# A change to a kernel

A Trainium2 kernel in raw Bass. Each change is traced through the code before it is run; then its result is given, and at the end why.

## The inputs

The reference program's inputs, by name, type and shape:

~~~text
x: float32 [32, 32, 256]
ctx_512: float32 [32, 257, 128]
L0_xattn_Wq: float32 [256, 256]
L0_xattn_bq: float32 [256]
L0_xattn_Wk: float32 [128, 256]
L0_xattn_bk: float32 [256]
L0_xattn_Wv: float32 [128, 256]
L0_xattn_bv: float32 [256]
L0_xattn_Wo: float32 [256, 256]
L0_xattn_bo: float32 [256]
L0_attn_gain: float32 []
L0_attn_w_q: float32 [256, 256]
L0_attn_w_k: float32 [256, 256]
L0_attn_w_v: float32 [256, 256]
L0_attn_w_o: float32 [256, 256]
L0_ffn_gate_w: float32 [8, 256]
L0_ffn_beta: float32 [8]
L0_ffn_gate_proj_w: float32 [8, 256, 512]
L0_ffn_up_proj_w: float32 [8, 256, 512]
L0_ffn_down_proj_w: float32 [8, 512, 256]
L0_ffn_shared_gate_w: float32 [1, 256, 512]
L0_ffn_shared_up_w: float32 [1, 256, 512]
L0_ffn_shared_down_w: float32 [1, 512, 256]
~~~

## The kernel

This version passes the check below. Parts that the changes do not touch are left out, as marked.

~~~python
import concourse.bass as bass
from concourse import mybir
from contextlib import ExitStack
F32 = mybir.dt.float32
F32R = mybir.dt.float32r
F16 = mybir.dt.float16
I32 = mybir.dt.int32
U32 = mybir.dt.uint32
ALU = mybir.AluOpType
ACT = mybir.ActivationFunctionType
AX = mybir.AxisListType
B, S, E = 32, 32, 256
LK, C = 257, 128
H, D = 16, 16
NE, M = 8, 512
P = 128
TOK = B * S
NT = TOK // P
SPT = P // S
G = 4
UW = 65
VP = 66
# ... lines 23 to 29 left out
VW = S + 1
EARLY = 6
# ... lines 32 to 37 stand in the diff
        def sb(name, shape, dt=F32, stack=ctx):
            return stack.enter_context(nc.sbuf_tensor(name, shape, dt))
# ... lines 40 to 42 left out
        bank = [quad[:, i, :] for i in range(4)] + [ctx.enter_context(nc.psum_tensor(f"bank{i}", [P, 512], F32)) for i in range(4, 8)]
        ident = sb("ident", [P, P])
        ident16 = sb("ident16", [P, P], F16)
# ... lines 46 to 56 left out
        xn = xrows[:, :, 0:E]
        pad_row = sb("pad_row", [P, RW])
        xnT = sb("xnT", [P, 2, TOK])
# ... lines 60 to 63 left out
        wq = sb("wq", [P, 2, E])
        wk = sb("wk", [P, E])
        wv = sb("wv", [P, E])
        wo = sb("wo", [P, 2, E])
        bqkv = sb("bqkv", [P, 3, 2])
        mask4 = sb("mask4", [P, 4])
        bo = sb("bo", [P, E])
# ... lines 71 to 74 left out
        sa = ExitStack()
        vT = sb("vT", [P, 2, B, VW], F32, sa)
# ... lines 77 to 81 left out
        qk = sb("qk", [P, NT, 512], F32, sa)
        wraw = qk[:, 0:4, :].rearrange("p w (o n) -> p w o n", o=2)
        wsq = qk[:, 4:8, :].rearrange("p w (o n) -> p w o n", o=2)
        prob = [sb(f"prob{i}", [P, G, LK], F32, sa) for i in range(4)]
        cTs = sb("cT", [P, 8 * LK], F32, sa)
        cT = [cTs[:, 4 * LK * i:4 * LK * (i + 1)].rearrange("p (b n) -> p b n", b=4) for i in range(2)]
        oT = cTs[:, 0:2 * TOK].rearrange("p (h n) -> p h n", h=2)
# ... lines 89 to 100 stand in the diff
        cat = [sb(f"cat{i}", [P, E], F32, sa) for i in range(2)]
        ccT = [sb(f"ccT{i}", [P, 2, P], F32, sa) for i in range(2)]
        clT = sb("clT", [P, B], F32, sa)
        clb = sb("clb", [P, B, S], F32, sa)
        bo_f = sb("bo_f", [P, E], F32, sa)
        wss = sb("wss", [P, 4, 2], F32, sa)
        wsc = sb("wsc", [P, 4, 2], F32, sa)
# ... lines 108 to 127 left out
        before = sb("before", [P, NE, NT + 1], F32, sc)
# ... lines 129 to 144 left out
        def s_(names):
            return [sem(n) for n in names.split()]
        ld_x, ld_w, ld_m, ld_b, ld_s, ld_e, ld_d, xs_pad = s_("ld_x ld_w ld_m ld_b ld_s ld_e ld_d xs_pad")
        ld_x0, ld_q, ld_k, ld_v, ld_g = s_("ld_x0 ld_q ld_k ld_v ld_g")
        ld_c = s_("ld_c0 ld_c1")
        pool_k, pool_c, dve_c, act_c = s_("pool_k pool_c dve_c act_c")
        ln_rows, vt_ones = s_("ln_rows vt_ones")
        n2_stat, n2_dev, n2_rows, N2_ps, n2_out = s_("n2_stat n2_dev n2_rows N2_ps n2_out")
        n3_stat, n3_dev, n3_rows, N3_ps, n3_out = s_("n3_stat n3_dev n3_rows N3_ps n3_out")
        res_bias = sem("res_bias")
        id_ok, mask_ok, id16_ok, cl_ok, v_ones = s_("id_ok mask_ok id16_ok cl_ok v_ones")
        ln1_stat, ln1_dev = s_("ln1_stat ln1_dev")
        w4_sq, w4_rt, w4_n, w4_ps, w4_ok = s_("w4_sq w4_rt w4_n w4_ps w4_ok")
# ... lines 158 to 164 stand in the diff
        QK_ps, qk_out, sq_ok, ss_ok, rt_ok, VT_ps, vt_out = s_("QK_ps qk_out sq_ok ss_ok rt_ok VT_ps vt_out")
        qn_ok, SB_ps, exb, far_ok, OB_ps, o_out, W2_ps, x3_ok = s_("qn_ok SB_ps exb far_ok OB_ps o_out W2_ps x3_ok")
        LG_ps, both_ok, RK_ps, gl_ok, ge_ok, te_ok, slot_ok, scat = s_("LG_ps both_ok RK_ps gl_ok ge_ok te_ok slot_ok scat")
        row_in = s_("row_in0 row_in1 row_in2 row_in3")
        g_hit, g_sel, added, info_ok = s_("g_hit g_sel added info_ok")
        XT_ps, xt_out, G_ps, GU_ps, silu_ok, hid_ok, HT_ps, ht_out, Y_ps, y_out = s_("XT_ps xt_out G_ps GU_ps silu_ok hid_ok HT_ps ht_out Y_ps y_out")
# ... lines 171 to 174 left out
        def diag(t):
            return wide[t % 2][:, :].rearrange("p (h c) -> p h c", h=4)[:, :, 0:4 * UW].rearrange("p h (g c) -> p g h c", c=UW)[:, :, :, 0:D]
        def sums(t):
            rows = wide[t % 2][:, 0:4 * WW].rearrange("p (h c) -> p h c", h=4)
            return rows[:, :, 0:4 * UW].rearrange("p h (g c) -> p g h c", c=UW)[:, :, :, UW - 1], rows[:, :, 4 * UW:WW].rearrange("p h g -> p g h")
# ... lines 180 to 187 stand in the diff
            return slice(2 * p * P, (2 * p + 2) * P)
        def qk_bank(t):
# ... lines 190 to 192 left out
        with nc.Block() as block:
            @block.sync
            def _(sp):
                def context(g):
                    sp.dma_start(cT[g % 2][:, :, :], a["ctxT"][g]).then_inc(ld_c[g % 2], 16)
                sp.dma_start(x[:, 0:1, :], x_rows[:, 0:1, :]).then_inc(ld_x0, 16)
                sp.dma_start(wk[:, :], a["L0_xattn_Wk"]).then_inc(ld_k, 16)
                sp.dma_start(bqkv[:, :, :], a["bqkv"]).then_inc(ld_k, 16)
                context(0)
                sp.dma_start(wq[:, :, :], a["L0_xattn_Wq"].rearrange("(k p) n -> p k n", p=P)).then_inc(ld_q, 16)
                sp.dma_start(wv[:, :], a["L0_xattn_Wv"]).then_inc(ld_v, 16)
                sp.dma_start(x[:, 1:8, :], x_rows[:, 1:8, :]).then_inc(ld_x, 16)
                context(1)
                sp.dma_start(wo[:, :, :], a["L0_xattn_Wo"].rearrange("(k p) n -> p k n", p=P)).then_inc(ld_w, 16)
                sp.dma_start(clT[:, :], a["clT"]).then_inc(ld_g, 16)
# ... lines 208 to 215 stand in the diff
                    sp.wait_ge(p_last, n + 1)
                    for h in range(4):
                        sp.dma_start(wide[t % 2][32 * j:32 * j + 32, h * WW:(h + 1) * WW], un[j][32 * h:32 * h + 32, :]).then_inc(ud[j], 16)
                    if j == 1 and t + 2 < NT:
                        sp.wait_ge(V_ps, 4 * t + 4)
                        context(t + 2)
                    if n == 3:
                        sp.wait_ge(pool_k, 3)
                        sp.dma_start(xs_dram.rearrange("(j p) e -> p j e", p=P),
                                     pad_row[:, :].rearrange("p (a e) -> p a e", a=1).to_broadcast([P, TILES, RW])).then_inc(xs_pad, 16)
                sp.wait_ge(WO_ps, NT)
                sp.dma_start(sgu[:, 0, :, :], a["L0_ffn_shared_gate_w"].rearrange("a (k p) m -> p (a k) m", p=P)).then_inc(ld_s, 16)
                sp.dma_start(sgu[:, 1, :, :], a["L0_ffn_shared_up_w"].rearrange("a (k p) m -> p (a k) m", p=P)).then_inc(ld_s, 16)
                sp.dma_start(sdn[:, :, :], a["L0_ffn_shared_down_w"].rearrange("a (k p) n -> p (a k) n", p=P)).then_inc(ld_s, 16)
                for e in range(NE):
                    sp.dma_start(wgu[:, e, 0, :, :], a["L0_ffn_gate_proj_w"][e].rearrange("(k p) m -> p k m", p=P)).then_inc(ld_e, 16)
                    sp.dma_start(wgu[:, e, 1, :, :], a["L0_ffn_up_proj_w"][e].rearrange("(k p) m -> p k m", p=P)).then_inc(ld_e, 16)
                sp.wait_ge(W2_ps, NT)
                for e in range(NE):
                    sp.dma_start(wdn[:, e, :, :], a["L0_ffn_down_proj_w"][e].rearrange("(k p) n -> p k n", p=P)).then_inc(ld_d, 16)
                def rows_in(n):
                    sp.dma_start(xrow[n % NR][:, :], xs_dram[n * P:(n + 1) * P, :]).then_inc(row_in[n % NR], 16)
                for t in range(NT):
                    sp.wait_ge(y_out, t + 1)
                    sp.dma_start(out_rows[:, t, :], acc[:, t, :]).then_inc(stored, 16)
                    if t == NT // 2:
                        sp.wait_ge(scat, 16 * 2 * NT)
                        for n in range(NR):
                            rows_in(n)
                for n in range(NR, TILES):
                    sp.wait_ge(XT_ps, n - NR + 1)
                    sp.wait_ge(g_hit, n - NR + 1)
                    sp.wait_ge(added, 16 * (n - NR + 1))
                    rows_in(n)
                sp.wait_ge(added, 16 * TILES)
                sp.wait_ge(stored, 16 * NT)
            @block.gpsimd
            def _(pool):
# ... lines 254 to 258 left out
                link(pool.memset(ident[:, :], 0.0))
                pool.affine_select(out=ident[:, :], in_=ident[:, :], compare_op=ALU.not_equal, fill=1.0,
# ... lines 261 to 263 left out
                link(pool.affine_select(out=head_mask[:, :, :], in_=head_mask[:, :, :], compare_op=ALU.is_ge, fill=0.0,
                                        base=0, pattern=[[-16, 8], [0, 16]], channel_multiplier=1))
# ... lines 266 to 272 stand in the diff
                    link(pool.memset(ap[:, :], v))
                pool.memset(vT[:, :, :, S:VW], 1.0).then_inc(vt_ones, 1)
# ... lines 275 to 277 left out
                pool.dma_start(bo[:, :], a["L0_xattn_bo"].partition_broadcast(P)).then_inc(ld_b, 16)
# ... lines 279 to 284 left out
                def masked_q(t):
                    pool.wait_ge(q_out, t + 1)
                    wait(pool, S_ps, 8 * (t - 1))
                    for f in range(2):
                        pool.tensor_tensor(out=qm[t % 2][:, f, :, :, :],
                                           in0=q_sb[t % 2][:, f, :].rearrange("p (b a q) -> p b a q", a=1, q=S).to_broadcast([P, 4, 4, S]),
                                           in1=mask4[:, :].rearrange("p (a h b) -> p a h b", a=1, b=1).to_broadcast([P, 4, 4, S]),
                                           op=ALU.mult).then_inc(qm_ok, 1)
# ... lines 293 to 321 stand in the diff
                            for o in range(2):
                                pool.tensor_scalar(out=wraw[:, w, o, :], in0=wraw[:, w, o, :], scalar1=wsc[:, w, o:o + 1], scalar2=1.0,
# ... lines 324 to 334 left out
                    if n == 3:
                        pool.wait_ge(bo_ok, 1)
# ... lines 337 to 348 left out
                for n in range(TILES):
                    pool.wait_ge(y_out, NT + n + 1)
                    wait(pool, added, 16 * n)
                    pool.indirect_dma_start(out, bass.IndirectOffsetOnAxis(ap=xrow[n % NR][:, E:E + 1].bitcast(I32), axis=0),
                                            yrow[n % 2][:, :], None, compute_op=ALU.add).then_inc(added, 16)
            @block.scalar
            def _(act):
                def copy(o, i):
                    return act.activation(o, i, ACT.Copy)
# ... lines 358 to 361 left out
                def n2_out_(p):
                    act.wait_ge(N2_ps, p + 1)
                    copy(xnT[:, :, pair(p)], bank[6][:, :].rearrange("p (k n) -> p k n", k=2)).then_inc(n2_out, 1)
                def n3_out_(p):
                    act.wait_ge(N3_ps, p + 1)
                    copy(xnT[:, :, pair(p)], bank[2 + p % 2][:, :].rearrange("p (k n) -> p k n", k=2)).then_inc(n3_out, 1)
                def qk_out_(t):
                    act.wait_ge(QK_ps, t + 1)
                    wait(act, ss_ok, t - 1)
                    act.activation(sq[t % 2][:, :], qk_bank(t)[:, :], ACT.Square).then_inc(sq_ok, 1)
                    copy(qk[:, t, :], qk_bank(t)[:, :]).then_inc(qk_out, 1)
                def vt_out_(p):
                    act.wait_ge(VT_ps, p + 1)
                    copy(vT[:, :, 8 * p:8 * p + 8, 0:S], vt_bank(p)[:, :].rearrange("p (h b s) -> p h b s", h=2, b=8)).then_inc(vt_out, 1)
# ... lines 376 to 378 left out
                def weights_(t):
                    act.wait_ge(SB_ps, t + 1)
                    if t == 0:
                        act.wait_ge(p_los, 2 * B)
                        act.wait_ge(p_last, B)
                    elif t >= 4:
                        act.wait_ge(OB_ps, t - 3)
                    act.activation(prob[t % 4][:, :, 0:256], quad[:, :, 0:256], ACT.Exp, bias=shift_c[:, 0:1]).then_inc(exb, 1)
# ... lines 387 to 389 left out
                def k_out(m, f):
                    act.wait_ge((K0_ps, K1_ps)[f], m + 1)
                    wait(act, S_ps, 2 * (m - 3) + f + 1)
# ... lines 393 to 406 stand in the diff
                        wait(act, p_los, 2 * (m - 3))
                        wait(act, p_last, m - 3)
                    for g in (2 * h, 2 * h + 1):
                        act.activation(prob[m % 4][:, g, :], quad[:, g, 0:LK], ACT.Exp, bias=negmax[m % 4][:, g:g + 1]).then_inc(exps, 1)
                def u_out_(n):
# ... lines 412 to 427 stand in the diff
                k_out(0, 0)
                k_out(0, 1)
                lnt_out_(0)
                v_hi_(0)
                k_out(1, 0)
                k_out(1, 1)
                v_hi_(1)
                first_norm(1, slice(1, NT))
                exp_(0, 0)
# ... lines 437 to 450 stand in the diff
                    if n in (0, 1):
                        for w in (2 * n, 2 * n + 1):
                            for o in range(2):
                                act.activation(wsq[:, w, o, :], wraw[:, w, o, :], ACT.Square, accum_out=wss[:, w, o:o + 1]).then_inc(w4_sq, 1)
# ... lines 455 to 467 stand in the diff
                        n2_out_(0)
                qk_out_(0)
# ... lines 470 to 500 left out
                def silu(q):
                    s = q % 2
                    act.wait_ge(G_ps, q + 1)
                    wait(act, hid_ok, q - 1)
                    act.activation(sg[s][:, :], bank[2 * s][:, :], ACT.Silu).then_inc(silu_ok, 1)
                def hidden(q):
                    act.wait_ge(HT_ps, q + 1)
                    wait(act, Y_ps, q - 1)
                    copy(hT[q % 2][:, :, :], bank[5][:, :].rearrange("p (k n) -> p k n", k=4)).then_inc(ht_out, 1)
# ... lines 510 to 520 left out
            def _(dve):
# ... lines 522 to 526 left out
                def tt(o, i0, i1, op):
                    return dve.tensor_tensor(out=o, in0=i0, in1=i1, op=op)
# ... lines 529 to 536 left out
                    dve.wait_ge(ln1_dev, i + 1)
                    link(dve.reciprocal(ln_rs[:, span], ln_rs[:, span]))
# ... lines 539 to 562 stand in the diff
                    total, plast = sums(t)
                    link(tt(den[t % 2][:, :, :], total, plast, ALU.add))
# ... lines 565 to 571 stand in the diff
                    dve.wait_ge(vl_out, t + 1)
                    dve.wait_ge(den_ok, t + 1)
                    link(tt(c4, c4, diag(t), ALU.add))
                    tt(c4, c4, den[t % 2][:, :, :].rearrange("p g (h a) -> p g h a", a=1).to_broadcast([P, G, 4, D]), ALU.mult).then_inc(cat_ok, 1)
# ... lines 576 to 582 stand in the diff
                def first_rows(t):
                    dve.tensor_scalar(out=xn[:, t, :], in0=x[:, t, :], scalar1=ln_mv[:, t, 0:1], scalar2=ln_rs[:, t:t + 1],
                                      op0=ALU.subtract, op1=ALU.mult).then_inc(ln_rows, 1)
# ... lines 586 to 594 left out
                def norm_rows(t, signal):
                    dve.tensor_scalar(out=xn[:, t, :], in0=x[:, t, :], scalar1=ln_mv[:, t, 0:1], scalar2=ln_rs[:, t:t + 1],
                                      op0=ALU.subtract, op1=ALU.mult).then_inc(signal, 1)
                def ss_(t):
                    dve.wait_ge(sq_ok, t + 1)
                    dve.tensor_reduce(ss[:, t, :], sq[t % 2][:, :].rearrange("p (h d) -> p h d", d=D), axis=AX.X, op=ALU.add).then_inc(ss_ok, 1)
                def scales(g):
                    r = rn[:, 4 * g:4 * g + 4, :]
                    dve.wait_ge(rt_ok, g + 1)
                    link(dve.tensor_scalar(out=r, in0=r, scalar1=D ** -0.5, scalar2=MP_EPS, op0=ALU.mult, op1=ALU.add))
                    link(dve.reciprocal(r, r))
                    link(dve.scalar_tensor_tensor(out=rw[:, 4 * g:4 * g + 4, :], in0=r[:, :, 0:H], scalar=S ** -0.5, in1=r[:, :, H:2 * H],
                                                  op0=ALU.mult, op1=ALU.mult))
                def qn_(t):
                    dve.wait_ge(qk_out, t + 1)
                    tt(heads(qk[:, t, 0:E]), heads(qk[:, t, 0:E]), rw[:, t, :].rearrange("p (h a) -> p h a", a=1).to_broadcast([P, H, D]),
# ... lines 611 to 617 stand in the diff
                def x3_(t):
                    dve.wait_ge(W2_ps, t + 1)
                    link(tt(xn[:, t, :], xn[:, t, :], bank[6 + t % 2][:, 0:E], ALU.add))
                    dve.scalar_tensor_tensor(out=x[:, t, :], in0=xn[:, t, :], scalar=MP_MIX, in1=x[:, t, :], op0=ALU.mult,
                                             op1=ALU.add).then_inc(x3_ok, 1)
# ... lines 623 to 632 left out
                dve.tensor_copy(ident16[:, :], ident[:, :]).then_inc(id16_ok, 1)
                dve.wait_ge(ld_k, 32)
                q_out_(0)
                v_lo_(0)
                dve.wait_ge(ld_x, 16)
                first_stats(range(1, NT))
                v_lo_(1)
                max_(0, 0)
# ... lines 641 to 672 stand in the diff
                        link(dve.reciprocal(wsc[:, :, :], wsc[:, :, :]))
# ... lines 674 to 772 left out
                tt(both[:, :, :], oh[:, 0, :, :], oh[:, 1, :, :], ALU.add).then_inc(both_ok, 1)
# ... lines 774 to 776 left out
                dve.tensor_reduce(gate[:, :, :], tmp[:, :, :, :], axis=AX.X, op=ALU.add).then_inc(gl_ok, 1)
# ... lines 778 to 807 left out
                def up(q):
# ... lines 809 to 811 left out
                    wait(dve, HT_ps, q - 1)
                    tt(hid[s][:, :], sg[s][:, :], bank[2 * s + 1][:, :], ALU.mult).then_inc(hid_ok, 1)
                def xt_(k):
# ... lines 815 to 820 left out
                    dve.tensor_reduce(gsel[k % NR][:, :], ghit[k % 2][:, :], axis=AX.X, op=ALU.add).then_inc(g_sel, 1)
                def y_(q):
                    s = q % 2
                    dve.wait_ge(Y_ps, q + 1)
                    if q < NT:
                        tt(acc[:, q, :], x[:, q, :], bank[6 + s][:, 0:E], ALU.add).then_inc(y_out, 1)
                    else:
                        k = q - NT
                        wait(dve, added, 16 * (k - 1))
# ... lines 830 to 847 left out
            def _(pe):
                def mm(o, l, r, first=True, last=True):
                    return pe.matmul(o, l, r, start=first, stop=last)
                def k_(m, f):
# ... lines 852 to 873 stand in the diff
                    pe.wait_ge((k0_out, k1_out)[h], m + 1)
                    if j == 0:
                        pe.wait_ge(qm_ok, 2 * t + h + 1)
                    if m > 0:
                        pe.wait_ge(exps, 4 * (m - 1) + 2 * h + 2)
                    for r in range(2):
# ... lines 880 to 920 stand in the diff
                    pe.wait_ge(w4_n, 8)
                    for w in range(2):
                        for o in range(2):
                            last = pe.transpose(bank[4][:, w * E + o * P:w * E + (o + 1) * P], wraw[:, 2 * half + w, o, k * P:(k + 1) * P], ident[:, :])
# ... lines 925 to 959 stand in the diff
                            last = pe.transpose(dst[:, (2 * k + i) * P:(2 * k + i + 1) * P], xn[:, 2 * p + i, k * P:(k + 1) * P], ident[:, :])
                    return last
                def n2_(p):
                    pe.wait_ge(n2_rows, 2 * p + 2)
                    if p == 0:
                        pe.wait_ge(v_los, B)
# ... lines 966 to 968 left out
                def qk_(t):
                    pe.wait_ge(n2_out, t // 2 + 1)
                    if t < 3:
                        pe.wait_ge(exps, 4 * B)
# ... lines 973 to 986 left out
                def sb_(t):
# ... lines 988 to 994 left out
                    for h in range(2):
                        for b in range(4):
                            rows = slice(S * b, S * b + S)
                            mm(quad[:, b, h * P:(h + 1) * P], far[0][rows, :], far[1][rows, :], True, False)
                        for b in range(4):
                            rows = slice(S * b, S * b + S)
                            last = mm(quad[:, b, h * P:(h + 1) * P], qk[rows, t, E + h * P:E + (h + 1) * P], qk[rows, t, h * P:(h + 1) * P], False, True)
                    last.then_inc(SB_ps, 1)
                def ob_(t):
# ... lines 1004 to 1010 stand in the diff
                        pe.wait_ge(o_out, t - 1)
                    pe.wait_ge(exb, t + 1)
# ... lines 1013 to 1019 stand in the diff
                    if t == 0:
                        pe.wait_ge(qk_out, NT)
                    elif t == 1:
# ... lines 1023 to 1035 left out
                def lg_(t):
                    pe.wait_ge(n3_out, t // 2 + 1)
                    if t == 0:
                        pe.wait_ge(ld_g, 32)
# ... lines 1040 to 1047 left out
                def up_half(q, n):
                    s = q % 2
                    if n == 0:
                        wait(pe, silu_ok, q - 1)
                        if q >= NT:
                            pe.wait_ge(xt_out, q - NT + 1)
                    else:
                        wait(pe, hid_ok, q - 1)
# ... lines 1056 to 1063 left out
                def hidden(q):
                    pe.wait_ge(hid_ok, q + 1)
                    wait(pe, ht_out, q)
# ... lines 1067 to 1069 left out
                def down(q):
                    s = q % 2
                    pe.wait_ge(ht_out, q + 1)
                    wait(pe, y_out, q - 1)
# ... lines 1074 to 1080 left out
                def rows(k):
                    pe.wait_ge(row_in[k % NR], (k // NR + 1) * 16)
                    wait(pe, xt_out, k)
# ... lines 1084 to 1094 left out
                q_(0)
                k_(1, 0)
                k_(1, 1)
                v_(1)
                s_(0, 0)
# ... lines 1100 to 1153 stand in the diff
                n2_(1)
                qk_(1)
                pe.wait_ge(x2_ok, NT - 1)
                vl_(NT - 1)
# ... lines 1158 to 1212 left out
                mm(bank[4][:, 128:192], tri[:, :], both[:, :, :].rearrange("p t e -> p (t e)")).then_inc(RK_ps, 1)
# ... lines 1214 to 1268 left out
~~~

## The check

Each version is built for the chip and then run in the instruction-level simulator with its race detector on. The run must end, and the outputs must be finite and agree with the reference within bounds. A version can fail by a data race, a semaphore race, a deadlock, NaN or inf, wrong values, a read of memory that it has not written, or a refusal by the build. The simulator fills memory that was never written with NaN and refuses most reads of bytes that still belong to an earlier tile.

## Change 1, to the kernel above

~~~diff
--- before.py
+++ after.py
@@ -32,6 +32,7 @@
 FAR = 16384.0
 RW = E + 8
 NR = 4
+NV = 6
 def perceiver_kernel(nc, a, out, xs_dram):
     ctx = ExitStack()
     with ctx:
@@ -89,12 +90,11 @@
         q_sb = [sb(f"q_sb{i}", [P, 2, P], F32, sa) for i in range(2)]
         qm = [sb(f"qm{i}", [P, 2, 4, 4, S], F32, sa) for i in range(2)]
         kT = [sb(f"kT{i}", [P, 2, LK], F32, sa) for i in range(3)]
-        v_hi = [sb(f"v_hi{i}", [P, 2, G, VP], F16, sa) for i in range(4)]
-        v_lo = [sb(f"v_lo{i}", [P, 2, G, VP], F16, sa) for i in range(4)]
+        v_hi = [sb(f"v_hi{i}", [P, 2, G, VP], F16, sa) for i in range(NV)]
+        v_lo = [sb(f"v_lo{i}", [P, 2, G, VP], F16, sa) for i in range(NV)]
         negmax = [sb(f"negmax{i}", [P, G], F32, sa) for i in range(4)]
-        p_hi = [sb(f"p_hi{i}", [P, G, 256], F16, sa) for i in range(2)]
-        p_lo = [sb(f"p_lo{i}", [P, G, 256], F16, sa) for i in range(2)]
-        pT = [sb(f"pT{i}", [P, 2, 8, P], F16, sa) for i in range(2)]
+        p16 = [sb(f"p16{i}", [P, 2, 2, 2, 256], F16, sa) for i in range(2)]
+        pT = [sb(f"pT{i}", [P, 2, 8, P], F16, sa) for i in range(3)]
         un = [sb(f"un{i}", [P, WW], F32, sa) for i in range(4)]
         wide = [sb(f"wide{i}", [P, 4 * WD], F32, sa) for i in range(2)]
         den = [sb(f"den{i}", [P, G, 4], F32, sa) for i in range(2)]
@@ -158,7 +158,8 @@
         LNT_ps, lnt_out, Q_ps, q_out, qm_ok = s_("LNT_ps lnt_out Q_ps q_out qm_ok")
         K0_ps, K1_ps, k0_out, k1_out, V_ps, v_his, v_los = s_("K0_ps K1_ps k0_out k1_out V_ps v_his v_los")
         S_ps, mx, exps, p_his, p_los, p_last = s_("S_ps mx exps p_his p_los p_last")
-        T0_ps, T1_ps, t_out0, t_out1, U_ps, u_out = s_("T0_ps T1_ps t_out0 t_out1 U_ps u_out")
+        U_ps, u_out = s_("U_ps u_out")
+        turned = s_("turned0 turned1 turned2")
         ud = s_("ud0 ud1 ud2 ud3")
         VL_ps, vl_out, cat_ok, CC_ps, cc_out, WO_ps, x2_ok, x2_st, BO_ps, bo_ok = s_("VL_ps vl_out cat_ok CC_ps cc_out WO_ps x2_ok x2_st BO_ps bo_ok")
         eps_ok, w4_dev, den_ok = s_("eps_ok w4_dev den_ok")
@@ -180,8 +181,6 @@
         def wait(eng, s, v):
             if not isinstance(v, int) or v > 0:
                 eng.wait_ge(s, v)
-        def v_bank(m):
-            return bank[4 if m < 2 else 6]
         def heads(v):
             return v.rearrange("p (h d) -> p h d", d=D)
         def pair(p):
@@ -208,8 +207,17 @@
                 sp.dma_start(gwT[:, :, :], a["gwT"]).then_inc(ld_g, 16)
                 for n, w in enumerate(("w_q", "w_k", "w_v", "w_o")):
                     sp.dma_start(wraw[:, n, :, :], a["L0_attn_" + w].rearrange("(o p) n -> p o n", p=P)).then_inc(ld_m, 16)
+                def turn(n):
+                    wait(sp, U_ps, n - 2)
+                    for h in range(2):
+                        sp.wait_ge(p_los, 2 * n + h + 1)
+                        sp.dma_start(pT[n % 3][:, h, :, :], p16[n % 2][:, h, :, :, :].rearrange("p a g k -> p (a g k)"),
+                                     transpose=True).then_inc(turned[n % 3], 16)
+                turn(0)
                 for n in range(B):
                     t, j = divmod(n, 4)
+                    if n + 1 < B:
+                        turn(n + 1)
                     if j == 0:
                         wait(sp, cat_ok, t - 1)
                     sp.wait_ge(u_out, n + 1)
@@ -266,7 +274,7 @@
                 link(pool.affine_select(out=head_mask[:, :, :], in_=head_mask[:, :, :], compare_op=ALU.is_ge, fill=0.0,
                                         base=15, pattern=[[16, 8], [0, 16]], channel_multiplier=-1))
                 pool.tensor_tensor(out=mask4[:, :], in0=head_mask[:, 0:4, 0], in1=head_mask[:, 4:8, 0], op=ALU.add).then_inc(mask_ok, 1)
-                for i in range(4):
+                for i in range(NV):
                     for v, one in ((v_hi, 1.0), (v_lo, 0.0)):
                         pool.memset(v[i][:, :, :, UW - 1:UW], one).then_inc(v_ones, 1)
                 for ap, v in ((ones, 1.0), (tri, 1.0), (shift_c, ATT_SHIFT)):
@@ -293,29 +301,29 @@
                 def split(n, h):
                     h2 = slice(2 * h, 2 * h + 2)
                     pool.wait_ge(exps, 4 * n + 2 * h + 2)
-                    if h == 0:
-                        wait(pool, T1_ps, n - 1)
-                    pool.tensor_scalar(out=p_hi[n % 2][:, h2, :], in0=prob[n % 4][:, h2, 0:256], scalar1=1.0, scalar2=0.0,
+                    if h == 0 and n >= 2:
+                        pool.wait_ge(turned[(n - 2) % 3], 32 * ((n - 2) // 3 + 1))
+                    pool.tensor_scalar(out=p16[n % 2][:, h, 0, :, :], in0=prob[n % 4][:, h2, 0:256], scalar1=1.0, scalar2=0.0,
                                        op0=ALU.mult, op1=ALU.add).then_inc(p_his, 1)
                     pool.wait_ge(p_his, 2 * n + h + 1)
-                    pool.tensor_tensor(out=p_lo[n % 2][:, h2, :], in0=prob[n % 4][:, h2, 0:256], in1=p_hi[n % 2][:, h2, :],
+                    pool.tensor_tensor(out=p16[n % 2][:, h, 1, :, :], in0=prob[n % 4][:, h2, 0:256], in1=p16[n % 2][:, h, 0, :, :],
                                        op=ALU.subtract).then_inc(p_los, 1)
                 def bias(t):
                     pool.wait_ge(ln_rows, t + 1)
                     pool.tensor_tensor(out=x[:, t, :], in0=x[:, t, :], in1=bo_f[:, :], op=ALU.add).then_inc(res_bias, 1)
                 pool.wait_ge(mask_ok, 1)
                 masked_q(0)
-                pool.wait_ge(ld_g, 32)
-                pool.tensor_copy(clb[:, :, :], clT[:, :].rearrange("p (b a) -> p b a", a=1).to_broadcast([P, B, S])).then_inc(cl_ok, 1)
-                masked_q(1)
                 for n in range(B):
                     t, j = divmod(n, 4)
                     split(n, 0)
                     split(n, 1)
                     wait(pool, ud[j], 64 * t)
                     pool.tensor_copy(un[j][:, 4 * UW:WW], prob[n % 4][:, :, 256:257].rearrange("p g a -> p (g a)")).then_inc(p_last, 1)
-                    if j == 0 and 1 <= t < NT - 1:
+                    if j == 0 and t < NT - 1:
                         masked_q(t + 1)
+                    if n == 1:
+                        pool.wait_ge(ld_g, 32)
+                        pool.tensor_copy(clb[:, :, :], clT[:, :].rearrange("p (b a) -> p b a", a=1).to_broadcast([P, B, S])).then_inc(cl_ok, 1)
                     if n == 2:
                         pool.wait_ge(w4_rt, 1)
                         for w in range(4):
@@ -393,14 +401,14 @@
                     act.activation(kT[m % 3][:, f, :], bank[6 + f][:, 0:LK], ACT.Identity, bias=bqkv[:, 1, f:f + 1]).then_inc((k0_out, k1_out)[f], 1)
                 def v_hi_(m):
                     act.wait_ge(V_ps, m + 1)
-                    wait(act, U_ps, m - 3)
-                    copy(v_hi[m % 4][:, :, :, 0:64].rearrange("p t g d -> p (t g) d"), v_bank(m)[:, :].rearrange("p (n d) -> p n d", d=64)).then_inc(v_his, 1)
+                    wait(act, U_ps, m - NV + 1)
+                    copy(v_hi[m % NV][:, :, :, 0:64].rearrange("p t g d -> p (t g) d"), bank[5][:, :].rearrange("p (n d) -> p n d", d=64)).then_inc(v_his, 1)
                 def lnt_out_(t):
                     act.wait_ge(LNT_ps, t + 1)
-                    copy(xnT[:, :, t * P:(t + 1) * P], bank[4 if t else 5][:, 0:2 * P].rearrange("p (k n) -> p k n", k=2)).then_inc(lnt_out, 1)
+                    copy(xnT[:, :, t * P:(t + 1) * P], bank[4][:, 0:2 * P].rearrange("p (k n) -> p k n", k=2)).then_inc(lnt_out, 1)
                 def cc_out_(t):
                     act.wait_ge(CC_ps, t + 1)
-                    copy(ccT[t % 2][:, :, :], bank[5][:, 0:2 * P].rearrange("p (k n) -> p k n", k=2)).then_inc(cc_out, 1)
+                    copy(ccT[t % 2][:, :, :], bank[4][:, 0:2 * P].rearrange("p (k n) -> p k n", k=2)).then_inc(cc_out, 1)
                 def exp_(m, h):
                     act.wait_ge(mx, 2 * m + h + 1)
                     if h == 0:
@@ -412,16 +420,6 @@
                     act.wait_ge(U_ps, n + 1)
                     wait(act, ud[n % 4], 64 * (n // 4))
                     copy(un[n % 4][:, 0:4 * UW], bank[7][:, 0:4 * UW]).then_inc(u_out, 1)
-                def step(n):
-                    if 0 <= n + 2 < B:
-                        exp_(n + 2, 0)
-                    if 0 <= n + 3 < B:
-                        k_out(n + 3, 0)
-                        k_out(n + 3, 1)
-                    if 0 <= n + 2 < B:
-                        exp_(n + 2, 1)
-                    if 0 <= n + 3 < B:
-                        v_hi_(n + 3)
                 act.wait_ge(eps_ok, 1)
                 first_norm(0, slice(0, 1))
                 act.wait_ge(ld_k, 32)
@@ -437,14 +435,30 @@
                 k_out(2, 0)
                 k_out(2, 1)
                 exp_(0, 1)
+                v_hi_(2)
                 exp_(1, 0)
-                v_hi_(2)
+                lnt_out_(1)
+                k_out(3, 0)
+                k_out(3, 1)
                 exp_(1, 1)
-                lnt_out_(1)
+                v_hi_(3)
+                exp_(2, 0)
+                exp_(2, 1)
                 for n in range(B):
                     t, j = divmod(n, 4)
-                    step(n)
-                    if j == 2 and t + 2 < NT:
+                    if n + 3 < B:
+                        exp_(n + 3, 0)
+                    if n + 4 < B:
+                        k_out(n + 4, 0)
+                    if t >= 1 and j == 3:
+                        cc_out_(t - 1)
+                    if n + 4 < B:
+                        k_out(n + 4, 1)
+                    if n + 3 < B:
+                        exp_(n + 3, 1)
+                    if n + 4 < B:
+                        v_hi_(n + 4)
+                    if j == 1 and t + 2 < NT:
                         lnt_out_(t + 2)
                     if n == 0:
                         act.wait_ge(ld_m, 64)
@@ -455,13 +469,11 @@
                     if n == 1:
                         act.wait_ge(w4_sq, 8)
                         act.activation(wsc[:, :, :], wss[:, :, :], ACT.Sqrt).then_inc(w4_dev, 1)
-                    if t in (1, 2) and j in (0, 1):
-                        i = 2 * (t - 1) + j
+                    if t in (1, 2) and j in (0, 3):
+                        i = 2 * (t - 1) + j // 3
                         act.wait_ge(w4_ps, i + 1)
                         copy(w4T[:, i % 2, 2 * (i // 2):2 * (i // 2) + 2, :], bank[4][:, :].rearrange("p (w o) -> p w o", w=2)).then_inc(w4_ok, 1)
                     u_out_(n)
-                    if t >= 1 and j == 3:
-                        cc_out_(t - 1)
                     if n == B - 3:
                         deviation(n2_stat, n2_dev, 0)
                     if n == B - 2:
@@ -539,24 +551,19 @@
                 def q_out_(t):
                     dve.wait_ge(Q_ps, t + 1)
                     wait(dve, qm_ok, 2 * (t - 1))
-                    src = bank[4 if t else 5]
+                    src = bank[4]
                     for f in range(2):
                         last = dve.tensor_scalar(out=q_sb[t % 2][:, f, :], in0=src[:, f * P:(f + 1) * P], scalar1=bqkv[:, 0, f:f + 1],
                                                  scalar2=float(D) ** -0.5, op0=ALU.add, op1=ALU.mult)
                     last.then_inc(q_out, 1)
                 def v_lo_(m):
                     dve.wait_ge(v_his, m + 1)
-                    tt(v_lo[m % 4][:, :, :, 0:64].rearrange("p t g d -> p (t g) d"), v_bank(m)[:, :].rearrange("p (n d) -> p n d", d=64),
-                       v_hi[m % 4][:, :, :, 0:64].rearrange("p t g d -> p (t g) d"), ALU.subtract).then_inc(v_los, 1)
+                    tt(v_lo[m % NV][:, :, :, 0:64].rearrange("p t g d -> p (t g) d"), bank[5][:, :].rearrange("p (n d) -> p n d", d=64),
+                       v_hi[m % NV][:, :, :, 0:64].rearrange("p t g d -> p (t g) d"), ALU.subtract).then_inc(v_los, 1)
                 def max_(m, h):
                     dve.wait_ge(S_ps, 2 * m + h + 1)
                     dve.tensor_reduce(negmax[m % 4][:, 2 * h:2 * h + 2], quad[:, 2 * h:2 * h + 2, 0:LK], axis=AX.X, op=ALU.max,
                                       negate=True).then_inc(mx, 1)
-                def t_out_(n, h):
-                    dve.wait_ge((T0_ps, T1_ps)[h], n + 1)
-                    wait(dve, U_ps, n - 1)
-                    dve.tensor_copy(pT[n % 2][:, h, :, :].rearrange("p s n -> p (s n)").bitcast(U32),
-                                    bank[4 + h][:, :].bitcast(U32)).then_inc((t_out0, t_out1)[h], 1)
                 def sums_(t):
                     for j in range(4):
                         dve.wait_ge(ud[j], 64 * (t + 1))
@@ -565,7 +572,7 @@
                     dve.reciprocal(den[t % 2][:, :, :], den[t % 2][:, :, :]).then_inc(den_ok, 1)
                 def last_key(t):
                     dve.wait_ge(VL_ps, t + 1)
-                    tt(cat[t % 2][:, :].rearrange("p (g h d) -> p g h d", g=G, h=4), bank[5][:, 0:E].rearrange("p (g h d) -> p g h d", g=G, h=4),
+                    tt(cat[t % 2][:, :].rearrange("p (g h d) -> p g h d", g=G, h=4), bank[4][:, 0:E].rearrange("p (g h d) -> p g h d", g=G, h=4),
                        sums(t)[1].rearrange("p g (h a) -> p g h a", a=1).to_broadcast([P, G, 4, D]), ALU.mult).then_inc(vl_out, 1)
                 def cat_(t):
                     c4 = cat[t % 2][:, :].rearrange("p (g h d) -> p g h d", g=G, h=4)
@@ -576,7 +583,7 @@
                 def x2_(t):
                     dve.wait_ge(WO_ps, t + 1)
                     dve.wait_ge(res_bias, t + 1)
-                    tt(x[:, t, :], x[:, t, :], bank[5][:, 0:E], ALU.add).then_inc(x2_ok, 1)
+                    tt(x[:, t, :], x[:, t, :], bank[4][:, 0:E], ALU.add).then_inc(x2_ok, 1)
                 def x2_stats(t):
                     dve.wait_ge(x2_ok, t + 1)
                     dve.bn_stats(ln_st[:, t, :], x[:, t, :]).then_inc(x2_st, 1)
@@ -611,7 +618,7 @@
                        ALU.mult).then_inc(qn_ok, 1)
                 def o_(t):
                     dve.wait_ge(OB_ps, t + 1)
-                    blk = bank[4 + t % 2][:, 0:8 * VW].rearrange("p (n v) -> p n v", n=8)
+                    blk = bank[5 - t % 2][:, 0:8 * VW].rearrange("p (n v) -> p n v", n=8)
                     link(dve.reciprocal(rden[t % 2][:, :], blk[:, :, S]))
                     tt(oT[:, :, t * P:(t + 1) * P].rearrange("p h (b s) -> p h b s", b=4), blk[:, :, 0:S].rearrange("p (h b) s -> p h b s", h=2),
                        rden[t % 2][:, :].rearrange("p (h b a) -> p h b a", h=2, a=1).to_broadcast([P, 2, 4, S]), ALU.mult).then_inc(o_out, 1)
@@ -641,32 +648,33 @@
                 max_(0, 1)
                 first_norm(1, slice(1, NT))
                 first_rows(1)
+                v_lo_(2)
                 max_(1, 0)
                 max_(1, 1)
-                v_lo_(2)
                 q_out_(1)
+                v_lo_(3)
+                max_(2, 0)
+                max_(2, 1)
                 for n in range(B):
                     t, j = divmod(n, 4)
-                    if n + 2 < B:
-                        max_(n + 2, 0)
+                    if n + 3 < B:
+                        max_(n + 3, 0)
                     if t >= 1 and j == 2:
                         last_key(t - 1)
-                    if t >= 2 and j == 1:
+                    if n + 3 < B:
+                        max_(n + 3, 1)
+                    if t >= 2 and j == 0:
                         x2_(t - 2)
-                    t_out_(n, 0)
-                    if n + 2 < B:
-                        max_(n + 2, 1)
-                    t_out_(n, 1)
-                    if j == 3 and t + 2 < NT:
+                    if n + 4 < B:
+                        v_lo_(n + 4)
+                    if j == 2 and t + 2 < NT:
                         q_out_(t + 2)
-                    if n + 3 < B:
-                        v_lo_(n + 3)
                     if j == 0 and t + 2 < NT:
                         first_rows(t + 2)
                     if n == 0:
                         dve.wait_ge(BO_ps, 1)
                         dve.wait_ge(ld_b, 16 * N_BIAS)
-                        tt(bo_f[:, :], bank[5][:, 0:E], bo[:, :], ALU.add).then_inc(bo_ok, 1)
+                        tt(bo_f[:, :], bank[4][:, 0:E], bo[:, :], ALU.add).then_inc(bo_ok, 1)
                     if n == 1:
                         dve.wait_ge(w4_dev, 1)
                         link(dve.tensor_scalar(out=wsc[:, :, :], in0=wsc[:, :, :], scalar1=E ** -0.5, scalar2=MP_EPS, op0=ALU.mult, op1=ALU.add))
@@ -852,22 +860,16 @@
                     if f == 0:
                         if m % 4 == 0:
                             pe.wait_ge(ld_c[m // 4 % 2], 16 * (m // 8 + 1))
-                        if m < 3:
-                            wait(pe, k0_out, m)
-                        else:
-                            pe.wait_ge(v_los, m)
-                    elif m < 4:
+                        wait(pe, k0_out, m)
+                    elif m < 5:
                         wait(pe, k1_out, m)
                     else:
-                        pe.wait_ge(u_out, m - 3)
+                        pe.wait_ge(u_out, m - 4)
                     mm(bank[6 + f][:, 0:LK], wk[:, f * P:(f + 1) * P], cT[m // 4 % 2][:, m % 4, :]).then_inc((K0_ps, K1_ps)[f], 1)
                 def v_(m):
-                    if m == 1:
-                        pe.wait_ge(v_los, 1)
-                    elif m > 1:
-                        pe.wait_ge(k0_out, m + 1)
+                    wait(pe, v_los, m)
                     for kt in range(2):
-                        last = mm(v_bank(m)[:, kt * E:(kt + 1) * E], cT[m // 4 % 2][:, m % 4, kt * P:(kt + 1) * P], wv[:, :])
+                        last = mm(bank[5][:, kt * E:(kt + 1) * E], cT[m // 4 % 2][:, m % 4, kt * P:(kt + 1) * P], wv[:, :])
                     last.then_inc(V_ps, 1)
                 def s_(m, h):
                     t, j = divmod(m, 4)
@@ -880,41 +882,29 @@
                         rows = slice(64 * r, 64 * r + 64)
                         last = mm(quad[:, 2 * h + r, 0:LK], qm[t % 2][rows, h, j, :, :].rearrange("p h q -> p (h q)"), kT[m % 3][rows, h, :])
                     last.then_inc(S_ps, 1)
-                def t_(n, h):
-                    pe.wait_ge(p_los, 2 * n + h + 1)
-                    wait(pe, (t_out0, t_out1)[h], n)
-                    dst = bank[4 + h][:, :].bitcast(F16)
-                    i = 0
-                    for src in (p_hi[n % 2], p_lo[n % 2]):
-                        for kt in range(2):
-                            for g in (2 * h, 2 * h + 1):
-                                last = pe.transpose(dst[:, i * P:(i + 1) * P], src[:, g, kt * P:(kt + 1) * P], ident16[:, :])
-                                i += 1
-                    last.then_inc((T0_ps, T1_ps)[h], 1)
                 def u_(n):
-                    pe.wait_ge(t_out0, n + 1)
-                    pe.wait_ge(t_out1, n + 1)
+                    pe.wait_ge(turned[n % 3], 32 * (n // 3 + 1))
                     pe.wait_ge(v_los, n + 1)
-                    pe.wait_ge(k1_out, min(n + 4, B))
+                    pe.wait_ge(k1_out, min(n + 5, B))
                     wait(pe, u_out, n)
                     for g in range(G):
                         h, r = divmod(g, 2)
                         i = 0
                         for kt in range(2):
                             for half, v in ((0, v_hi), (0, v_lo), (1, v_hi)):
-                                last = mm(bank[7][:, g * UW:(g + 1) * UW], pT[n % 2][:, h, 4 * half + 2 * kt + r, :], v[n % 4][:, kt, g, 0:UW], i == 0, i == 5)
+                                last = mm(bank[7][:, g * UW:(g + 1) * UW], pT[n % 3][:, h, 4 * half + 2 * r + kt, :], v[n % NV][:, kt, g, 0:UW], i == 0, i == 5)
                                 i += 1
                     last.then_inc(U_ps, 1)
                 def lnt_(t):
                     pe.wait_ge(ln_rows, t + 1)
                     for f in range(2):
-                        last = pe.transpose(bank[4 if t else 5][:, f * P:(f + 1) * P], xn[:, t, f * P:(f + 1) * P], ident[:, :])
+                        last = pe.transpose(bank[4][:, f * P:(f + 1) * P], xn[:, t, f * P:(f + 1) * P], ident[:, :])
                     last.then_inc(LNT_ps, 1)
                 def q_(t):
                     pe.wait_ge(lnt_out, t + 1)
                     for f in range(2):
                         for k in range(2):
-                            last = mm(bank[4 if t else 5][:, f * P:(f + 1) * P], wq[:, k, f * P:(f + 1) * P], xnT[:, k, t * P:(t + 1) * P], k == 0, k == 1)
+                            last = mm(bank[4][:, f * P:(f + 1) * P], wq[:, k, f * P:(f + 1) * P], xnT[:, k, t * P:(t + 1) * P], k == 0, k == 1)
                     last.then_inc(Q_ps, 1)
                 def w4_(i):
                     half, k = divmod(i, 2)
@@ -925,35 +915,58 @@
                     last.then_inc(w4_ps, 1)
                 def vl_(t):
                     pe.wait_ge(cl_ok, 1)
-                    mm(bank[5][:, 0:E], clb[:, 4 * t:4 * t + 4, :].rearrange("f b s -> f (b s)"), wv[:, :]).then_inc(VL_ps, 1)
+                    mm(bank[4][:, 0:E], clb[:, 4 * t:4 * t + 4, :].rearrange("f b s -> f (b s)"), wv[:, :]).then_inc(VL_ps, 1)
                 def cc_(t):
                     pe.wait_ge(cat_ok, t + 1)
                     for f in range(2):
-                        last = pe.transpose(bank[5][:, f * P:(f + 1) * P], cat[t % 2][:, f * P:(f + 1) * P], ident[:, :])
+                        last = pe.transpose(bank[4][:, f * P:(f + 1) * P], cat[t % 2][:, f * P:(f + 1) * P], ident[:, :])
                     last.then_inc(CC_ps, 1)
                 def wo_(t):
                     pe.wait_ge(cc_out, t + 1)
                     for k in range(2):
-                        last = mm(bank[5][:, 0:E], ccT[t % 2][:, k, :], wo[:, k, :], k == 0, k == 1)
+                        last = mm(bank[4][:, 0:E], ccT[t % 2][:, k, :], wo[:, k, :], k == 0, k == 1)
                     last.then_inc(WO_ps, 1)
-                def bank4_free(n):
-                    t, j = divmod(n, 4)
-                    if j == 2 and t + 2 < NT:
-                        pe.wait_ge(lnt_out, t + 3)
-                    elif j == 3 and t + 2 < NT:
-                        pe.wait_ge(q_out, t + 3)
-                    elif t in (1, 2) and j in (0, 1):
-                        pe.wait_ge(w4_ok, 2 * (t - 1) + j + 1)
-                def bank5_free(n):
+                def inner(n):
                     t, j = divmod(n, 4)
                     if n == 0:
-                        pe.wait_ge(bo_ok, 1)
+                        pe.wait_ge(q_out, 2)
+                        pe.wait_ge(ld_w, 16)
+                        for k in range(2):
+                            last = mm(bank[4][:, 0:E], bqkv[:, 2, k:k + 1].to_broadcast([P, P]), wo[:, k, :], k == 0, k == 1)
+                        last.then_inc(BO_ps, 1)
                     elif t >= 2 and j == 0:
-                        pe.wait_ge(x2_ok, t - 1)
+                        pe.wait_ge(w4_ok, min(2 * (t - 1), 4))
+                        wo_(t - 2)
                     elif t >= 1 and j == 1:
+                        if t == 1:
+                            pe.wait_ge(w4_ok, 1)
+                        elif t == 2:
+                            pe.wait_ge(w4_ok, 3)
+                        else:
+                            pe.wait_ge(x2_ok, t - 1)
+                        vl_(t - 1)
+                    elif t >= 1 and j == 3:
+                        wait(pe, q_out, min(t + 2, NT))
                         pe.wait_ge(vl_out, t)
-                    elif t >= 1 and j == 3:
-                        pe.wait_ge(cc_out, t)
+                        cc_(t - 1)
+                def outer(n):
+                    t, j = divmod(n, 4)
+                    if j == 1 and t + 2 < NT:
+                        if t == 0:
+                            pe.wait_ge(bo_ok, 1)
+                        else:
+                            pe.wait_ge(vl_out, t)
+                        lnt_(t + 2)
+                    elif j == 2 and t + 2 < NT:
+                        q_(t + 2)
+                    elif t in (1, 2) and j in (0, 3):
+                        if j == 3:
+                            pe.wait_ge(cc_out, t)
+                        elif t == 1:
+                            pe.wait_ge(q_out, 3)
+                        else:
+                            pe.wait_ge(x2_ok, 1)
+                        w4_(2 * (t - 1) + j // 3)
                 def transposed(dst, p):
                     for k in range(2):
                         for i in range(2):
@@ -1004,7 +1017,7 @@
                     pe.wait_ge(vt_out, t // 2 + 1)
                     if t == 0:
                         pe.wait_ge(vt_ones, 1)
-                        pe.wait_ge(t_out0, B)
+                        pe.wait_ge(v_los, B)
                     elif t == 1:
                         pe.wait_ge(x2_ok, NT)
                     else:
@@ -1013,7 +1026,7 @@
                     for h in range(2):
                         for b in range(4):
                             n = 4 * h + b
-                            last = mm(bank[4 + t % 2][:, n * VW:(n + 1) * VW], prob[t % 4][:, b, h * P:(h + 1) * P], vT[:, h, 4 * t + b, :])
+                            last = mm(bank[5 - t % 2][:, n * VW:(n + 1) * VW], prob[t % 4][:, b, h * P:(h + 1) * P], vT[:, h, 4 * t + b, :])
                     last.then_inc(OB_ps, 1)
                 def w2_(t):
                     pe.wait_ge(o_out, t + 1)
@@ -1100,54 +1113,33 @@
                 s_(0, 1)
                 k_(2, 0)
                 k_(2, 1)
+                v_(2)
                 s_(1, 0)
                 s_(1, 1)
-                v_(2)
-                pe.wait_ge(v_los, 2)
+                pe.wait_ge(q_out, 1)
                 lnt_(1)
                 q_(1)
-                pe.wait_ge(q_out, 2)
-                pe.wait_ge(v_ones, 8)
-                pe.wait_ge(id16_ok, 1)
+                k_(3, 0)
+                k_(3, 1)
+                v_(3)
+                s_(2, 0)
+                s_(2, 1)
+                pe.wait_ge(v_ones, 2 * NV)
                 for n in range(B):
-                    t, j = divmod(n, 4)
-                    if n + 2 < B:
-                        s_(n + 2, 0)
-                    if n > 0:
-                        bank4_free(n - 1)
-                    t_(n, 0)
                     if n + 3 < B:
-                        k_(n + 3, 0)
-                    if n + 2 < B:
-                        s_(n + 2, 1)
-                    if n > 0:
-                        bank5_free(n - 1)
-                    t_(n, 1)
+                        s_(n + 3, 0)
+                    if n + 4 < B:
+                        k_(n + 4, 0)
                     if n + 3 < B:
-                        k_(n + 3, 1)
-                        v_(n + 3)
+                        s_(n + 3, 1)
+                    inner(n)
+                    if n + 4 < B:
+                        k_(n + 4, 1)
+                        v_(n + 4)
+                    outer(n)
                     if n == B - 1:
                         n2_(0)
-                    if (j == 2 and t + 2 < NT) or (j == 3 and t + 2 < NT) or (t in (1, 2) and j in (0, 1)):
-                        pe.wait_ge(t_out0, n + 1)
-                    if j == 2 and t + 2 < NT:
-                        lnt_(t + 2)
-                    elif j == 3 and t + 2 < NT:
-                        q_(t + 2)
-                    elif t in (1, 2) and j in (0, 1):
-                        w4_(2 * (t - 1) + j)
                     u_(n)
-                    if n == 0:
-                        pe.wait_ge(ld_w, 16)
-                        for k in range(2):
-                            last = mm(bank[5][:, 0:E], bqkv[:, 2, k:k + 1].to_broadcast([P, P]), wo[:, k, :], k == 0, k == 1)
-                        last.then_inc(BO_ps, 1)
-                    elif t >= 2 and j == 0:
-                        wo_(t - 2)
-                    elif t >= 1 and j == 1:
-                        vl_(t - 1)
-                    elif t >= 1 and j == 3:
-                        cc_(t - 1)
                 pe.wait_ge(w4_ok, 4)
                 qk_(0)
                 wo_(NT - 2)
~~~

### Trace

1. Hunks in order.
 - `NV = 6` is added. `v_hi`/`v_lo` go from 4 to 6 slots; `p_hi`/`p_lo` become `p16` [P,2,2,2,256] ×2; `pT` goes from 2 to 3 slots.
 - `T0_ps, T1_ps, t_out0, t_out1` go; `turned0..2` come. `v_bank` goes, and V always uses bank 5.
 - SP gains `turn(n)`, two transposing DMAs per n.
 - Pool: memsets run over NV, `split` writes `p16` and waits on `turned`, and the `masked_q` and `clb` order changes.
 - ACT: V from bank 5, lnt/cc from bank 4, prologue and loop one trip deeper (n+3, n+4), `cc_out_`, `lnt_out_` and the w4 copies moved.
 - DVE: sources move to banks 4 and 5, `t_out_` goes, the loop is deeper, and `x2_` and `q_out_` move earlier. `last_key` stays at j == 2.
 - PE: `k_`, `v_` and `u_` waits change, `t_` goes, and lnt/q/vl/cc/wo/BO/w4 share bank 4, sequenced by `inner` and `outer`. `ob_` uses `bank[5 - t % 2]`.

2. Transposed layout. The source `"p a g k -> p (a g k)"` has 2·2·256 = 1024 columns, so 128-column block s = 4a + 2g + kt. `u_` reads `pT[n % 3][:, h, 4 * half + 2 * r + kt, :]`, the same index with half = a and r = g. The operands are 2-byte, on 128 partitions, in SBUF, and issued from SP; the Trainium skill's DMA page restricts the plain transpose to HWDGE queues, 2-byte types and partition counts in multiples of 16, all of which are met. All printed transposes are on SP, so there is one stream. The layout agrees.

3. Is `turned` counted properly? Each n adds 32 to `turned[n % 3]`, and `u_(n)` waits for 32·(n//3+1). n = 0 needs 32 on turned0, n = 3 needs 64, and n = 31 needs 32·11 on turned1, after n = 1, 4, ..., 31 (11 turns). Two DMAs share one semaphore, but only the full sum is awaited. `turn(n+3)` waits for `U_ps` ≥ n+1, hence after `u_(n)` has passed its wait. The same wait protects `pT[n % 3]`. `split(n)` waits for the turn of n−2 before rewriting `p16[n % 2]`. Closed.

4. V slots and bank 5. `v_hi_(m)` waits `U_ps` ≥ m−5, which means `u_(m-6)` has finished with slot m % 6. `v_(m)` waits `v_los` ≥ m, so `v_lo_(m-1)` has left bank 5, and `v_hi_(m-1)` came before it. The column UW−1 is filled by 12 memsets, matching `pe.wait_ge(v_ones, 2 * NV)`. Closed.

5. Banks 6 and 7. `k_(m,0)` waits `k0_out` ≥ m. `k_(m,1)` for m ≥ 5 waits `u_out` ≥ m−4, so `u_(m-5)` has been copied out. `u_(n)` waits `k1_out` ≥ min(n+5, 32) and `u_out` ≥ n. Bank 7 thus alternates K1 of n+4 with U of n. Closed.

6. Bank 4 ordering at j == 3: is `wait(pe, q_out, min(t + 2, NT))` one short? At t = 1, `q_(3)` was issued at n = 6 and its drain brings `q_out` to 4, while the wait asks for 3. `cc_(0)` also waits `cat_ok` ≥ 1. `cat_(0)` needs `vl_out` from `last_key(0)` at n = 6 and is not called in the printed head of the loop, so its call follows `q_out_(3)` on the DVE queue. The skill's PSUM page calls the VectorE queue strict FIFO, so that drain precedes `cat_ok`. The shortfall is covered.

7. PE and DVE trips against each other, n = 0 to 4. Prologue: `s_(0)`, `s_(1)`, `s_(2)`, so `S_ps` reaches 6; DVE takes `max_(0..2)`. At n = 0 PE issues `s_(3,0)`, `k_(4,0)`, `s_(3,1)`, then BO, K1, V. DVE at n = 0 takes `max_(3,·)`, `v_lo_(4)` and `bo_f`. At n = 1 `outer` waits `bo_ok` ≥ 1, which DVE supplied at n = 0. At n = 4 `outer` waits `q_out` ≥ 3, from DVE trip 2. In each of these, the DVE event belongs to an earlier or already fed trip.

8. Trip n = 5 (t = 1, j = 1) on PE. The head issues `s_(8,0)`, `k_(9,0)`, `s_(8,1)`. After these, `S_ps` can reach 2·9 = 18 and no more. `inner(5)` waits `w4_ok` ≥ 1 (ACT trip 4) and issues `vl_(0)`, incrementing `VL_ps`. Then come `k_(9,1)` and `v_(9)`. `outer(5)`: j == 1 and t + 2 = 3 < 8, t is not 0, so `pe.wait_ge(vl_out, t)` with t = 1 stands before `lnt_(3)`. Which DVE instruction satisfies it, and can it be reached?

9. `vl_out` is incremented by `last_key(t)` only. Its call is `if t >= 1 and j == 2: last_key(t - 1)`, so `last_key(0)` runs in DVE trip n = 6. In that trip the first statement is `max_(n + 3, 0)` = `max_(9, 0)`, which does `dve.wait_ge(S_ps, 2 * m + h + 1)`, that is 19.

10. The 19th increment comes from `s_(9, 0)`. PE calls `s_(n + 3, 0)` at the head of trip n = 6. PE is held in `outer(5)` of trip 5, before `u_(5)` and before trip 6. So PE waits for `vl_out` 1, DVE waits for `S_ps` 19 ahead of `last_key(0)`, and the supplier of 19 sits behind PE's wait.

11. Can another path break the loop? The only printed `s_` calls before trip 6 reach m = 8, and program order on each engine's stream is fixed. An earlier hidden `last_key(0)` would duplicate the printed call, so none is presumed. ACT and Pool increment neither `S_ps` nor `vl_out`. In the old code `vl_(0)` came after `u_(5)` at the end of trip 5 and PE went on: `s_(n + 2, 0)` of trip 6 was issued, and `bank5_free(5)`, waiting for `vl_out`, came after both S halves of trip 6. The new wait stands one trip earlier than that. The cycle is closed, independent of timing.

12. Remaining places. `ob_(0)` on bank 5 waits `v_los` ≥ 32; `ob_(1)` on bank 4 waits `x2_ok` ≥ 8. `context(t+2)` waits `V_ps` ≥ 4t+4, reached by PE trip 4t−1. The qk and vt bank tables are left out. None of these precedes the stall in trip 5.

13. Forecast: up to PE trip 4 the handshakes hold. In trip 5 PE and DVE wait on each other through `vl_out` and `S_ps` on every schedule, so the run should not end. No certain race, unwritten read or refusal was found before it.

Verdict before the run: it deadlocks (chance of passing: 4 in 100).

### Result

The version deadlocked.

~~~text
DeadlockException: Deadlock detected!
simulate(): machine quiescent with 10 timeline(s) still parked — deadlock:
  Core 0: PE waits for DVE, DVE waits for PE.
  Core 0: PE is stuck at I-3549 (EventSemaphore, just before kernel.py:901): vl_out (Sem172) is 0 and must be >= 1. DVE I-2318 (TensorTensor, kernel.py:540) would add 1, but comes 1 instruction after I-2316, where DVE is stuck; 7 more instructions would add to it.
  Core 0: DVE is stuck at I-2316 (TensorReduce, kernel.py:565): S_ps (Sem156) is 18 and must be >= 19. PE I-3583 (Matmult, kernel.py:858) would add 1, but comes 31 instructions after I-3549, where PE is stuck; 45 more instructions would add to it.
  Core 0: ACT is stuck at I-1432 (Activation, kernel.py:365): LNT_ps (Sem144) is 3 and must be >= 4. PE I-3551 (Matmult, kernel.py:901) would add 1, but comes 2 instructions after I-3549, where PE is stuck; 4 more instructions would add to it.
  Core 0: SP is stuck at I-134 (EventSemaphore, just before kernel.py:226): u_out (Sem163) is 5 and must be >= 6. ACT I-1435 (Activation, kernel.py:365) would add 1, but comes 2 instructions after I-1432, where ACT is stuck; 26 more instructions would add to it.
  Core 0: PL is stuck at I-803 (EventSemaph
~~~

## Trying a fix

Steps 8 to 10 already found this cycle. PE at kernel.py:901 is `outer(5)`, wanting `vl_out` 1; DVE at line 565 is `max_(9, 0)`, with `S_ps` 18 of 19. I-3583 is in `s_(9, 0)`, I-2318 is `last_key(0)`. The repair puts that call ahead of the maximum.

~~~diff
--- before.py
+++ after.py
@@ -658,8 +658,8 @@
                 for n in range(B):
                     t, j = divmod(n, 4)
+                    if t >= 1 and j == 2:
+                        last_key(t - 1)
                     if n + 3 < B:
                         max_(n + 3, 0)
-                    if t >= 1 and j == 2:
-                        last_key(t - 1)
                     if n + 3 < B:
                         max_(n + 3, 1)
~~~

`last_key(0)` then needs only `VL_ps` 1 from `inner(5)`, and DVE trip 5 needs nothing behind `outer(5)`. The same holds for `outer(9)` up to `outer(21)`. Calls in the left-out tail of trip 5 still precede it. The main risk is the left-out `cat_` call: if it stands in the tail of trip 7, `v_lo_(11)` ahead of it would wait for `v_(11)`, behind `cc_(0)`. The one-short `q_out` wait rests on it too. Chance of passing: 77 in 100.

The patched version passed the check.

The run confirms the cure in the simulator (the patched version was not run on a chip): `last_key(0)` is reachable with what PE has issued before the wait in `outer(5)`; `v_lo_(9)` in DVE trip 5 still needs `v_(9)`, which comes after `inner(5)`. One swap on the same queue keeps the whole change. It gives up only that `max_(n + 3, 0)` could start before `last_key`. The feared `cat_` call was a guess at left-out lines; the pass rules out trip 7's tail for `cat_(0)`, and `q_out` stays one short.

## Why change 1 failed

The rule that decides the case comes from the code: each engine takes its own stream in order, so a wait is lost when its supplier stands behind a wait that only later work of the waiting engine can meet. Before the change, the wait for `vl_out` came after both S halves of its trip. A chip would hang too: the Trainium skill's page on hangs lists an unsatisfiable set of semaphore waits as a cause.

The trace in hindsight. The forecast was right, and steps 8 to 10 decided it. Step 12 ends with a false sentence that does not touch the verdict: of its places, `context(2)` does precede the stall, since SP calls it in its trip 1 and `k_(8, 0)` in PE trip 4 waits for that load with `ld_c[0]` >= 32. Step 11's account of the earlier code recounts correctly; DVE's `last_key(0)` stood there behind `max_(8, 0)` only. Step 6 rested on a `cat_` call in left-out lines. The patched version keeps `min(t + 2, NT)` and passes, which fits that step: `cat_(0)` must follow `last_key(0)` in trip 6 and, in the left-out tail, `q_out_(3)`. The pass also shows no fault in the transposed `pT` layout and the `turned` counts of steps 2 and 3 in the simulator, since the patch leaves those lines alone.

To carry over. When a wait in a software-pipelined loop is moved to an earlier trip, or the loop is deepened, find the trip in which the other engine issues the increment, and check that every wait ahead of it there can be met by what the waiting engine has already issued.
